# A change to a kernel

A Trainium2 kernel in Tile for eight cores. Each change is traced through the code before it is run; then its result is given, and at the end why.

## The inputs

From the reference program:

~~~python
kernel_name = 'mk_seq_preln_d2_jaxref_r8_6f1332'
~~~

The reference program's inputs, by name, type and shape, before any split over the cores:

~~~text
L0_attn_x: bfloat16 [16, 256, 128]
L0_attn_w_qkv: bfloat16 [384, 128]
L0_attn_w_o: bfloat16 [128, 128]
L0_ffn_wf: bfloat16 [128, 128]
L0_ffn_uf: bfloat16 [128, 128]
L0_ffn_bf: bfloat16 [128]
L0_ffn_wi: bfloat16 [128, 128]
L0_ffn_ui: bfloat16 [128, 128]
L0_ffn_bi: bfloat16 [128]
L0_ffn_wc: bfloat16 [128, 128]
L0_ffn_uc: bfloat16 [128, 128]
L0_ffn_bc: bfloat16 [128]
L0_ffn_wo: bfloat16 [128, 128]
L0_ffn_uo: bfloat16 [128, 128]
L0_ffn_bo: bfloat16 [128]
L0_ffn_in_c: bfloat16 [128]
L1_attn_Wq: bfloat16 [128, 128]
L1_attn_Wk: bfloat16 [128, 128]
L1_attn_Wv: bfloat16 [128, 128]
L1_attn_Wo: bfloat16 [128, 128]
L1_ffn_gate_w: bfloat16 [64, 128]
L1_ffn_gate_bias: bfloat16 [64]
L1_ffn_We_gate: bfloat16 [64, 128, 64]
L1_ffn_We_up: bfloat16 [64, 128, 64]
L1_ffn_We_down: bfloat16 [64, 64, 128]
L1_ffn_Ws_gate: bfloat16 [128, 64]
L1_ffn_Ws_up: bfloat16 [128, 64]
L1_ffn_Ws_down: bfloat16 [64, 128]
~~~

## The kernel

This version passes the check below. Parts that the changes do not touch are left out, as marked.

~~~python
import numpy as np
import concourse.bass as bass
from concourse import mybir
from concourse.masks import make_identity
F32, BF, FP = mybir.dt.float32, mybir.dt.bfloat16, mybir.dt.float16
AF, ALU, AX = mybir.ActivationFunctionType, mybir.AluOpType, mybir.AxisListType
GROUPS = [list(range(8))]
EPS = 1e-5
def input_shard_spec():
    return {}
def _positions():
    eps = float(np.finfo(np.float32).eps)
    idx = np.arange(256, dtype=np.float32)
    scale = (1.0 / (10000.0 ** (np.arange(0, 8, 2, dtype=np.float32) / 8) + eps)).astype(np.float32)
# ... lines 15 to 20 stand in the diff
    mm = nc.tensor.matmul
    with (
        tc.sbuf_pool(name="const", bufs=1) as cp,
        tc.sbuf_pool(name="work", bufs=1) as wp,
        tc.sbuf_pool(name="loop", bufs=3) as lp,
        tc.psum_pool(name="psum", bufs=1) as pp,
    ):
        def bank(k, shape, dt, name):
            return pp.tile(shape, dt, name=name, offset=2048 * k)
        def after(dma, inst, why):
            tc.add_manual_dep(
                dma.ins, inst.ins.name,
                mybir.DependencyInfo(mybir.DependencyClass.Sync, mybir.DependencyReason.DATA), reason=why,
            )
        with tc.manual_schedule(engines={mybir.EngineType.PE, mybir.EngineType.Activation, mybir.EngineType.DVE}):
            x = ins["L0_attn_x"]
            raw = cp.tile([128, 10, 128], BF, name="raw")
            W = {n: i for i, n in enumerate(("wv", "wo0", "wi", "wf", "wc", "ui", "uf", "uc", "wo", "uo"))}
            nc.scalar.dma_start(out=raw[:, 0, :], in_=ins["L0_attn_w_qkv"][256:384, :])
            nc.scalar.dma_start(out=raw[:, 1, :], in_=ins["L0_attn_w_o"][:, :])
            pid = nc.sync.partition_id()
            xo = cp.tile([128, 4, 128], BF, name="xo")
            xs = cp.tile([128, 4, 128], BF, name="xs")
            nc.sync.dma_start(
                out=xo[:].rearrange("p (b i) d -> p b (i d)", b=2),
                in_=x[bass.ds(pid * 2, 2), :, :].rearrange("b (p i) d -> p b (i d)", i=2),
            )
            for j in range(4):
                nc.sync.dma_start(out=xs[:, j, :], in_=x[4 * j : 4 * j + 4, bass.ds(pid * 32, 32), :])
            rows = cp.tile([1, 4, 128], BF, name="rows")
            for i, k in enumerate(("bi", "bf", "bc")):
                nc.sync.dma_start(out=rows[:, i, :], in_=ins["L0_ffn_" + k][:].unsqueeze(0))
            inc = cp.tile([128, 1], BF, name="inc")
            nc.sync.dma_start(out=inc[:], in_=ins["L0_ffn_in_c"][:].unsqueeze(1))
            for k in ("wo", "uo"):
                nc.sync.dma_start(out=raw[:, W[k], :], in_=ins["L0_ffn_" + k][:, :])
            gwr = cp.tile([64, 128], BF, name="gwr")
            nc.sync.dma_start(out=gwr[:], in_=ins["L1_ffn_gate_w"][:, :])
            nc.sync.dma_start(out=rows[:, 3, :], in_=ins["L0_ffn_bo"][:].unsqueeze(0))
            sqkvo = cp.tile([128, 4, 128], BF, name="sqkvo")
            for i, k in enumerate(("Wq", "Wk", "Wv", "Wo")):
                nc.sync.dma_start(out=sqkvo[:, i, :], in_=ins["L1_attn_" + k][:, :])
            gbias = cp.tile([128, 64], BF, name="gbias")
            nc.sync.dma_start(out=gbias[:], in_=ins["L1_ffn_gate_bias"][:].unsqueeze(0).broadcast_to([128, 64]))
            wsg = cp.tile([128, 2, 64], BF, name="wsg")
            nc.sync.dma_start(out=wsg[:, 0, :], in_=ins["L1_ffn_Ws_gate"][:, :])
            nc.sync.dma_start(out=wsg[:, 1, :], in_=ins["L1_ffn_Ws_up"][:, :])
            wsd = cp.tile([64, 128], BF, name="wsd")
            nc.sync.dma_start(out=wsd[:], in_=ins["L1_ffn_Ws_down"][:, :])
            epst = cp.tile([128, 1], F32, name="epst")
            nc.vector.memset(epst[:], EPS)
            warm = cp.tile([128, 2], F32, name="warm")
# ... lines 73 to 93 left out
            def rstd(rs, mv, sl, name):
                n = sl.stop - sl.start
                ve = wp.tile([128, n], F32, name="ve_" + name)
                nc.gpsimd.tensor_scalar(out=ve[:], in0=mv[:, sl, 1], scalar1=EPS, scalar2=1.0, op0=ALU.add, op1=ALU.mult)
                nc.gpsimd.tensor_tensor(rs[:, sl], ve[:], mhalf[:, 0:n], op=ALU.pow)
# ... lines 99 to 102 left out
            def center(dst, src, mv, rs, i):
                nc.vector.tensor_scalar(
                    out=dst, in0=src, scalar1=mv[:, i, 0:1], scalar2=rs[:, i : i + 1], op0=ALU.subtract, op1=ALU.mult
                )
            gp = bank(5, [128, 2], F32, "gp")
# ... lines 108 to 141 left out
            with tc.collective(replica_groups=GROUPS, shared_outs=[vall[:]], sems=1) as cc:
                (rs_,) = cc.sems
                cc.remote_dma_broadcast_einops(vall[:], umine[:], remote_sem=rs_, repeat="R p f -> S p R f")
# ... lines 145 to 219 left out
            wg = cp.tile([128, 64, 64], BF, name="wg")
            wu = cp.tile([128, 64, 64], BF, name="wu")
            wd = cp.tile([128, 16, 2, 128], BF, name="wd")
# ... lines 223 to 238 left out
            tri = cp.tile([128, 128], BF, name="tri")
# ... lines 240 to 294 left out
            PF = {
# ... lines 296 to 299 left out
            AFl = {
# ... lines 301 to 303 left out
            DF = {
# ... lines 305 to 308 left out
            def run(table, t):
                for f, *a in table.get(t, ()):
                    f(*a)
                    if f is f_ag:
                        rstd(rs2, mv2, slice(a[0], a[0] + 1), f"2{a[0]}")
            run(DF, -1)
            for t in range(16):
                gv = gview(t // 4)[:, t % 4, :, :]
                for s, n in enumerate(("ui", "uf", "uc")):
                    mm(gv[:, s, :], wT[n + "v"][:], pv[:, 0, :], start=False, stop=(t == 0), skip_group_check=True)
                    if t:
                        mm(gv[:, s, :], wT[n + "w"][:], pv[:, 1, :], start=False, stop=True, skip_group_check=True)
                run(PF, t)
                nc.scalar.activation(st[:, 0:3, :], gv[:, 0:3, :], AF.Tanh)
                run(AFl, t)
                pv = lp.tile([128, 2, 32], FP, name="pv", tag="pv")
                nc.vector.scalar_tensor_tensor(
                    out=pv[:], in0=st[:, 0:2, :], scalar=1.0, in1=st[:, 2:4, :], op0=ALU.add, op1=ALU.mult
                )
                if t < 15:
                    st = lp.tile([128, 4, 32], F32, name="st", tag="st")
                    nc.vector.scalar_tensor_tensor(
                        out=st[:, 3, :], in0=pv[:, 1, :], scalar=0.5, in1=pv[:, 0, :], op0=ALU.mult, op1=ALU.add
                    )
                run(DF, t)
            cT = wp.tile([128, 2, 8, 32], FP, name="cT")
            with tc.collective(replica_groups=GROUPS, shared_outs=[cT[:]], sems=1) as cc:
                (rs_,) = cc.sems
                cc.remote_dma_broadcast_einops(cT[:], pv[:], remote_sem=rs_, repeat="R p v f -> S p v R f")
# ... lines 338 to 340 left out
            x2 = wp.tile([128, 4, 128], F32, name="x2")
            h = wp.tile([128, 4, 128], F32, name="h")
            mv3 = wp.tile([128, 4, 2], F32, name="mv3")
            rs3 = wp.tile([128, 4], F32, name="rs3")
            xn3 = wp.tile([128, 4, 128], FP, name="xn3")
            xT3 = wp.tile([128, 2, 256], FP, name="xT3")
            qT = wp.tile([128, 2, 256], FP, name="qT")
            kM = wp.tile([128, 2, 4, 256], FP, name="kM")
            tp3, PQ, V = {}, {}, {}
            st3 = wp.tile([128, 4, 6], F32, name="st3")
            def A_hp(i):
                for v, n in enumerate(("uov", "uow")):
                    mm(hv(i), cTf[:, v, i % 2 : 256 : 2], wT[n][:], start=False, stop=(v == 1), skip_group_check=True)
            def A_h(i):
                return nc.scalar.activation(h[:, i, :], hv(i), AF.Tanh)
            def A_x2(i):
                nc.vector.tensor_add(x2[:, i, :], x1[:, i, :], h[:, i, :])
            def A_bn(i):
# ... lines 359 to 366 stand in the diff
                else:
                    PQ[b] = bank(6, [128, 512], F32, "pq1")
# ... lines 369 to 378 stand in the diff
                if eng == "a":
                    nc.scalar.copy(dst, tp3[b][:])
                else:
                    nc.vector.tensor_copy(dst, tp3[b][:])
            def A_qk(b):
                for w in (1, 0):
                    mm(PQ[b][:, 256 * w : 256 * w + 256], sqkvo[:, w, :], xT3[:, b, :], start=False, stop=True, skip_group_check=True)
            def A_vv(b):
# ... lines 387 to 394 stand in the diff
                else:
                    nc.vector.tensor_scalar(
                        out=kM[:, b, j, :], in0=PQ[b][:, 256:512], scalar1=kmask[:, j : j + 1], scalar2=None, op0=ALU.mult
                    )
            def A_v(b, eng):
                src = V[b][:].rearrange("p q (h d) -> p q h d", h=16)
                if eng == "a":
# ... lines 402 to 430 stand in the diff
                    O[b] = bank(7 - b, [128, 2, 16, 9], F32, f"O{b}")
                o = O[b]
                for a in range(2):
                    hh = 4 * (2 * gpair + a) + j
                    mm(o[:, 0, hh, :], P[u][:, a, 0:128], va[:, b, 0, hh, :], start=True, stop=True, skip_group_check=True)
                    mm(o[:, 1, hh, :], P[u][:, a, 128:256], va[:, b, 0, hh, :], start=True, stop=False, skip_group_check=True)
                    mm(o[:, 1, hh, :], P[u][:, a, 256:384], va[:, b, 1, hh, :], start=False, stop=True, skip_group_check=True)
            x3 = wp.tile([128, 4, 128], F32, name="x3")
            mv4 = wp.tile([128, 4, 2], F32, name="mv4")
            rs4 = wp.tile([128, 4], F32, name="rs4")
            xn4 = wp.tile([128, 4, 128], F32, name="xn4")
            xT4 = wp.tile([128, 4, 128], BF, name="xT4")
            xT4f = wp.tile([128, 4, 128], F32, name="xT4f")
            cwd = [nc.dram_tensor(f"cwd{b}", [64, 256], BF) for b in range(2)]
            cwb = [cp.tile([128, 16, 256], BF, name=f"cwb{b}") for b in range(2)]
            Q = [{}, {}]
            def tile1(b, name, shape, dt=F32):
                Q[b][name] = wp.tile(shape, dt, name=f"{name}{b}")
# ... lines 449 to 457 stand in the diff
                    rec[:].rearrange("p q h -> p (q h)").unsqueeze(2).broadcast_to([128, 32, 8]),
                )
            def p_tpo(b):
                Q[b]["tpo"] = bank(7 - b, [128, 2, 128], FP, f"tpo{b}")
                for q in range(2):
                    nc.tensor.transpose(Q[b]["tpo"][:, q, :], Q[b]["on"][:, q, :], idh[:])
            def p_onT(b, eng):
                dst = tile1(b, "onT", [128, 256], FP)[:]
                src = Q[b]["tpo"][:].rearrange("p q t -> p (q t)")
                if eng == "a":
                    nc.scalar.copy(dst, src)
                else:
                    nc.vector.tensor_copy(dst, src)
            def p_ao(b):
                Q[b]["ao"] = bank(7 - b, [128, 2, 128], F32, f"ao{b}")
                for q in range(2):
                    mm(Q[b]["ao"][:, q, :], Q[b]["onT"][:, q:256:2], sqkvo[:, 3, :], start=True, stop=True)
            def p_x3(b):
                nc.vector.tensor_add(x3[:, two(b), :], Q[b]["ao"][:], x2[:, two(b), :])
            def p_ln(b):
                st4 = tile1(b, "st4", [128, 2, 6])
                for q in range(2):
# ... lines 480 to 486 stand in the diff
            def p_tq(b):
                Q[b]["tq"] = bank(7 - b, [128, 2, 128], F32, f"tq{b}")
                for q in range(2):
                    nc.tensor.transpose(Q[b]["tq"][:, q, :], xn4[:, 2 * b + q, :], idf[:])
            def p_xTf(b):
                nc.vector.tensor_copy(xT4f[:, two(b), :], Q[b]["tq"][:])
            def p_xT(b, eng):
                if eng == "a":
                    nc.scalar.copy(xT4[:, two(b), :], Q[b]["tq"][:])
                else:
                    nc.vector.tensor_copy(xT4[:, two(b), :], Q[b]["tq"][:])
            def r_lg(b):
                Q[b]["lg"] = bank(7 - b, [128, 2, 64], F32, f"lg{b}")
                for q in range(2):
                    mm(Q[b]["lg"][:, q, :], xT4f[:, 2 * b + q, :], gwT[:], start=True, stop=True)
            def r_th(b):
                nc.scalar.activation(tile1(b, "th", [128, 2, 64])[:], Q[b]["lg"][:], AF.Tanh, scale=0.5)
            def r_sc(b):
                sc = tile1(b, "sc", [128, 2, 64])
                nc.vector.tensor_scalar(out=sc[:], in0=Q[b]["th"][:], scalar1=0.5, scalar2=0.5, op0=ALU.mult, op1=ALU.add)
                nc.vector.tensor_add(tile1(b, "sb", [128, 2, 64])[:], sc[:], gbias[:].unsqueeze(1).broadcast_to([128, 2, 64]))
            def r_max(b, q):
                if q == 0:
                    tile1(b, "m8", [128, 16, 8])
                for gq in range(8):
                    nc.vector.max(out=Q[b]["m8"][:, 8 * q + gq, :], in_=Q[b]["sb"][:, q, 8 * gq : 8 * gq + 8])
            def r_grp(b):
                m8 = Q[b]["m8"]
                gs = tile1(b, "gs", [128, 2, 8])
                nc.vector.tensor_add(gs[:].rearrange("p q g -> p (q g)"), m8[:, :, 0], m8[:, :, 1])
                g8 = tile1(b, "g8", [128, 2, 8])
                pen = tile1(b, "pen", [128, 2, 8])
# ... lines 519 to 524 left out
            def r_mk(b):
                nc.vector.tensor_tensor(
                    tile1(b, "mk", [128, 2, 64])[:].rearrange("p q (g e) -> p (q g) e", g=8),
                    Q[b]["sb"][:].rearrange("p q (g e) -> p (q g) e", g=8),
                    Q[b]["pen"][:].rearrange("p q g -> p (q g)").unsqueeze(2).broadcast_to([128, 16, 8]),
                    op=ALU.add,
                )
            def r_top(b):
                t8 = tile1(b, "t8", [128, 2, 8])
                mr = tile1(b, "mr", [128, 2, 64])
                mk = Q[b]["mk"]
                for q in range(2):
                    nc.vector.max(out=t8[:, q, :], in_=mk[:, q, :])
                for q in range(2):
                    nc.vector.match_replace(out=mr[:, q, :], in_to_replace=t8[:, q, :], in_values=mk[:, q, :], imm_value=1e30)
            def r_sel(b):
                wsel = tile1(b, "wsel", [128, 2, 64])
                ssum = tile1(b, "ssum", [128, 2])
                for q in range(2):
                    nc.vector.scalar_tensor_tensor(
                        out=wsel[:, q, :], in0=Q[b]["mr"][:, q, :], scalar=1e29, in1=Q[b]["sc"][:, q, :], op0=ALU.is_ge,
                        op1=ALU.mult, accum_out=ssum[:, q : q + 1],
                    )
            def r_sum(b):
                rsum = tile1(b, "rsum", [128, 2])
                nc.vector.tensor_scalar(out=rsum[:], in0=Q[b]["ssum"][:], scalar1=1e-20, scalar2=None, op0=ALU.add)
                nc.vector.reciprocal(rsum[:], rsum[:])
            def r_cw(b):
                cw = tile1(b, "cw", [128, 2, 64], BF)
                for q in range(2):
                    nc.vector.tensor_scalar(
                        out=cw[:, q, :], in0=Q[b]["wsel"][:, q, :], scalar1=Q[b]["rsum"][:, q : q + 1], scalar2=2.5,
                        op0=ALU.mult, op1=ALU.mult,
                    )
            def r_tcw(b):
                Q[b]["tcw"] = bank(7 - b, [64, 2, 128], BF, f"tcw{b}")
                for q in range(2):
                    nc.tensor.transpose(Q[b]["tcw"][:, q, :], Q[b]["cw"][:, q, :], idb[:])
            def r_out(b):
                cwT = tile1(b, "cwT", [64, 256], BF)
                nc.vector.tensor_copy(cwT[:], Q[b]["tcw"][:].rearrange("p q t -> p (q t)"))
                nc.sync.dma_start(out=cwd[b][:, :], in_=cwT[:])
                src = cwd[b][:, :].rearrange("(q e) t -> e q t", e=4)
                for c in range(2):
                    for e in range(4):
                        nc.sync.dma_start(
# ... lines 571 to 685 stand in the diff
                with tc.collective(replica_groups=GROUPS, shared_outs=[oall[b][:]], sems=1) as cc:
                    (rs_,) = cc.sems
                    cc.remote_dma_broadcast_einops(oall[b][:], om[:].rearrange("p q d -> p (q d)"), remote_sem=rs_, repeat="R p f -> S p R f")
                    cc.wait_inc(rs_, 16, acquire=[oall[b][:]])
# ... lines 690 to 745 stand in the diff
~~~

## The check

Each version is built for the chip and then run in the instruction-level simulator with its race detector on. The run must end, and the outputs must be finite and agree with the reference within bounds. A version can fail by a data race, a semaphore race, a deadlock, NaN or inf, wrong values, a read of memory that it has not written, or a refusal by the build. The simulator fills memory that was never written with NaN and refuses most reads of bytes that still belong to an earlier tile. Tile gives a tile its slot at its first write; tiles of one tag take their slots in the order in which the code first writes them, while other ready work may be reordered; a deadlock over slots is found when the kernel is built.

## Change 1, to the kernel above

~~~diff
--- before.py
+++ after.py
@@ -15,6 +15,73 @@
     ang = (idx[:, None] * scale[None, :]).astype(np.float32)
     pos = np.stack([np.sin(ang), np.cos(ang)], axis=-1).reshape(256, 8)
     return np.ascontiguousarray(np.tile(pos.T, (16, 1))).astype(np.float32)
+class Plan:
+    AFTER = {"PE": 190, "ACT": 110, "DVE": 100, "POOL": 100, "DMA": 60}
+    def __init__(self):
+        self.eng, self.dep, self.fn, self.bias = [], [], [], []
+        self.users, self.last = {}, {}
+    def op(self, eng, fn, deps=(), ps=(), bias=0):
+        k = len(self.eng)
+        dep = set(deps)
+        for t in ps:
+            dep |= t["war"]
+            t["users"].add(k)
+        self.eng.append(eng)
+        self.dep.append(dep)
+        self.fn.append(fn)
+        self.bias.append(bias)
+        return k
+    def tile(self, *banks):
+        war = set()
+        for b in banks:
+            war |= self.last[b]["users"] if b in self.last else set()
+        t = {"war": war, "users": set()}
+        for b in banks:
+            self.last[b] = t
+        return t
+    def run(self, emit=True):
+        n = len(self.eng)
+        best = [min(e.values()) for e in self.eng]
+        out = [[] for _ in range(n)]
+        for k in range(n):
+            for d in self.dep[k]:
+                out[d].append(k)
+        rank = [0] * n
+        for k in reversed(range(n)):
+            rank[k] = best[k] + max((rank[j] + 100 for j in out[k]), default=0) + self.bias[k]
+        missing = [len(d) for d in self.dep]
+        ready = [0] * n
+        free = {}
+        pend = {k for k in range(n) if missing[k] == 0}
+        start, end, chosen = {}, {}, {}
+        now = 0
+        while pend:
+            took = False
+            for k in sorted(pend, key=lambda k: (-rank[k], k)):
+                if ready[k] > now:
+                    continue
+                for e in sorted(self.eng[k], key=lambda e: self.eng[k][e]):
+                    if free.get(e, 0) <= now:
+                        start[k], end[k], chosen[k] = now, now + self.eng[k][e], e
+                        free[e] = end[k]
+                        pend.discard(k)
+                        for j in out[k]:
+                            missing[j] -= 1
+                            ready[j] = max(ready[j], end[k] + self.AFTER[e])
+                            if missing[j] == 0:
+                                pend.add(j)
+                        took = True
+                        break
+                if took:
+                    break
+            if not took:
+                times = [t for t in free.values() if t > now] + [ready[k] for k in pend if ready[k] > now]
+                now = min(times)
+        order = sorted(range(n), key=lambda k: (start[k], k))
+        if emit:
+            for k in order:
+                self.fn[k](chosen[k])
+        return order, start, end, chosen
 def kernel(tc, ins, outs):
     nc = tc.nc
     out = outs[0]
@@ -359,8 +426,6 @@
                 nc.vector.bn_stats(out=st3[:, i, :], in_=x2[:, i, :])
             def A_ag(i):
                 nc.vector.bn_aggr(out=mv3[:, i, :], in_=st3[:, i, :])
-                if i % 2:
-                    rstd(rs3, mv3, slice(i - 1, i + 1), f"3{i}")
             def A_pos(b):
                 if b == 0:
                     PQ[b] = bank(0, [128, 512], F32, "pq0")
@@ -369,10 +434,10 @@
                 for w in (1, 0):
                     mm(PQ[b][:, 256 * w : 256 * w + 256], idh[:], posT[:], start=(w == 1), stop=False, skip_group_check=True)
             def A_xn(i):
+                center(xn3[:, i, :], x2[:, i, :], mv3, rs3, i)
+            def A_tp(i):
                 if i % 2 == 0:
                     tp3[i // 2] = bank(6 + i // 2, [128, 2, 128], FP, f"tp3{i}")
-                center(xn3[:, i, :], x2[:, i, :], mv3, rs3, i)
-            def A_tp(i):
                 nc.tensor.transpose(tp3[i // 2][:, i % 2, :], xn3[:, i, :], idh[:])
             def A_xT(b, eng):
                 dst = xT3[:, b, :].rearrange("c (p i) -> c i p", i=2)
@@ -387,8 +452,11 @@
                 V[b] = bank(1 if b == 0 else 6, [128, 2, 128], F32, f"v{b}")
                 for q in range(2):
                     mm(V[b][:, q, :], xT3[:, b, 128 * q : 128 * q + 128], sqkvo[:, 2, :], start=True, stop=True, skip_group_check=True)
-            def A_q(b):
-                nc.vector.tensor_copy(qT[:, b, :], PQ[b][:, 0:256])
+            def A_q(b, eng):
+                if eng == "a":
+                    nc.scalar.copy(qT[:, b, :], PQ[b][:, 0:256])
+                else:
+                    nc.vector.tensor_copy(qT[:, b, :], PQ[b][:, 0:256])
             def A_k(b, j, eng):
                 if eng == "a":
                     nc.scalar.activation(kM[:, b, j, :], PQ[b][:, 256:512], AF.Copy, scale=kmask[:, j : j + 1])
@@ -402,29 +470,29 @@
                     nc.scalar.copy(va[:, b, :, :, 0:8], src)
                 else:
                     nc.vector.tensor_copy(va[:, b, :, :, 0:8], src)
+            sslot = [1, 2, 1, 2] + [(u + 2) % 3 for u in range(4, 16)]
             units = [(b, j, gpair) for b in range(2) for j in range(4) for gpair in range(2)]
             S, P, O = {}, {}, {}
             def B_s(u):
                 b, j, gpair = units[u]
-                S[u] = bank(2 * ((u + 1) % 3), [128, 2, 512], F32, f"S{u}")
+                S[u] = bank(2 * sslot[u], [128, 2, 512], F32, f"S{u}")
                 for c in range(2):
                     for a in range(2):
                         r = slice(32 * (2 * gpair + a), 32 * (2 * gpair + a) + 32)
                         cols, q0 = (slice(0, 256), 0) if c == 0 else (slice(256, 384), 128)
                         mm(S[u][:, a, cols], kM[r, b, j, 128 * c : 128 * c + 128], qT[r, b, q0:], start=True, stop=True)
             def B_e(u):
-                P[u] = lp.tile([128, 2, 384], BF, name="P", tag="P", bufs=6)
+                P[u] = lp.tile([128, 2, 384], BF, name="P", tag="P", bufs=12)
                 nc.scalar.activation(P[u][:], S[u][:, :, 0:384], AF.Exp, scale=float(128.0**-0.5))
-            def B_m(u):
-                for a in range(2):
-                    dg = P[u][:, a, :].rearrange("p (c q) -> p c q", c=3)[:, 0:3:2, :]
-                    if a:
-                        nc.gpsimd.affine_select(
-                            out=dg, in_=dg, pattern=[[0, 2], [1, 128]], compare_op=ALU.is_ge, fill=0.0, base=0,
-                            channel_multiplier=-1,
-                        )
-                    else:
-                        nc.vector.tensor_tensor(dg, dg, tri[:].unsqueeze(1).broadcast_to([128, 2, 128]), op=ALU.min)
+            def B_m(u, a, eng):
+                dg = P[u][:, a, :].rearrange("p (c q) -> p c q", c=3)[:, 0:3:2, :]
+                if eng == "POOL":
+                    nc.gpsimd.affine_select(
+                        out=dg, in_=dg, pattern=[[0, 2], [1, 128]], compare_op=ALU.is_ge, fill=0.0, base=0,
+                        channel_multiplier=-1,
+                    )
+                else:
+                    nc.vector.tensor_tensor(dg, dg, tri[:].unsqueeze(1).broadcast_to([128, 2, 128]), op=ALU.min)
             def B_o(u):
                 b, j, gpair = units[u]
                 if b not in O:
@@ -449,9 +517,10 @@
                 return Q[b][name]
             def two(b):
                 return slice(2 * b, 2 * b + 2)
+            def p_rec(b):
+                nc.vector.reciprocal(tile1(b, "rec", [128, 2, 16])[:], O[b][:, :, :, 8])
             def p_on(b):
-                rec = tile1(b, "rec", [128, 2, 16])
-                nc.vector.reciprocal(rec[:], O[b][:, :, :, 8])
+                rec = Q[b]["rec"]
                 nc.vector.tensor_mul(
                     tile1(b, "on", [128, 2, 128], FP)[:].rearrange("p q (h d) -> p (q h) d", d=8),
                     O[b][:].rearrange("p q h d -> p (q h) d")[:, :, 0:8],
@@ -480,7 +549,6 @@
                     nc.vector.bn_stats(out=st4[:, q, :], in_=x3[:, 2 * b + q, :])
                 for q in range(2):
                     nc.vector.bn_aggr(out=mv4[:, 2 * b + q, :], in_=st4[:, q, :])
-                rstd(rs4, mv4, two(b), f"4{b}")
             def p_xn(b):
                 for q in range(2):
                     center(xn4[:, 2 * b + q, :], x3[:, 2 * b + q, :], mv4, rs4, 2 * b + q)
@@ -571,115 +639,53 @@
                             out=cwb[b][32 * e : 32 * e + 32, 8 * c : 8 * c + 8, :],
                             in_=src[e, 8 * c : 8 * c + 8, :].unsqueeze(0).broadcast_to([32, 8, 256]),
                         )
-            A_pos(0)
-            for i in range(4):
-                A_hp(i)
-            h0 = A_h(0)
-            after(
-                nc.sync.dma_start(
-                    out=wd[:].rearrange("p q s h -> p q (s h)"),
-                    in_=ins["L1_ffn_We_down"][:, :, :].rearrange("(q e) (f s) h -> (e f) q (s h)", e=4, s=2),
-                ),
-                h0, "after the second exchange",
-            )
-            for i in range(1, 4):
-                A_h(i)
-            A_x2(0)
-            A_x2(1)
-            A_bn(0)
-            A_bn(1)
-            A_ag(0)
-            A_ag(1)
-            A_x2(2)
-            A_x2(3)
-            A_bn(2)
-            A_bn(3)
-            A_ag(2)
-            A_ag(3)
-            for i in range(2):
-                A_xn(i)
-                A_tp(i)
-            A_xT(0, "a")
-            A_qk(0)
-            A_k(0, 0, "a")
-            A_q(0)
-            B_s(0)
-            B_s(1)
-            A_vv(0)
-            A_k(0, 1, "v")
-            A_v(0, "v")
-            A_k(0, 2, "v")
-            A_k(0, 3, "v")
-            PF = {
-                0: [(A_tp, 2), (A_tp, 3), (A_pos, 1)], 2: [(A_qk, 1)], 7: [(A_vv, 1)],
-                10: [(p_tpo, 0)], 11: [(p_ao, 0)], 14: [(p_tq, 0)], 15: [(r_lg, 0)],
-            }
-            DF = {
-                -1: [(A_xn, 2), (A_xn, 3)], 1: [(A_xT, 1, "v")], 2: [(A_q, 1)], 3: [(A_k, 1, 0, "v")], 4: [(A_k, 1, 1, "v")],
-                5: [(A_k, 1, 2, "v")], 6: [(A_k, 1, 3, "v")], 7: [(A_v, 1, "v")],
-                9: [(p_on, 0)], 10: [(p_onT, 0, "v")], 11: [(p_x3, 0), (p_ln, 0)], 13: [(p_xn, 0)],
-                14: [(p_xTf, 0), (p_xT, 0, "v")],
-            }
-            run(DF, -1)
-            for u in range(16):
-                B_e(u)
-                if u + 2 < 16:
-                    B_s(u + 2)
-                run(PF, u)
-                run(DF, u)
-                B_m(u)
-                if u:
-                    B_o(u - 1)
             oall = [cp.tile([128, 8, 256], BF, name=f"oall{b}") for b in range(2)]
             T, T2, y = {}, {}, {}
             def xf(b):
                 return xT4[:, 2 * b : 2 * b + 2, :].rearrange("p a t -> p (a t)")
-            turn = [4]
-            def gu(n):
-                t = [bank((turn[0] + k) % 6, [128, n], F32, f"gu{turn[0] + k}") for k in range(2)]
-                turn[0] += 2
-                return t
-            def shared(b):
-                Gp, Up = gu(256)
-                mm(Gp[0:64, :], wsg[:, 0, :], xf(b), start=True, stop=True)
-                mm(Up[0:64, :], wsg[:, 1, :], xf(b), start=True, stop=True)
-                Ss = tile1(b, "Ss", [64, 256], BF)
-                nc.scalar.activation(Ss[:], Gp[0:64, :], AF.Silu)
-                Q[b]["Us"] = Up
-            def shared_t(b):
-                nc.vector.tensor_mul(tile1(b, "Ts", [64, 256], BF)[:], Q[b]["Us"][0:64, :], Q[b]["Ss"][:])
-            def shared_y(b):
-                y[b] = bank(7 - b, [128, 2, 128], F32, f"y{b}")
-                for q in range(2):
-                    mm(y[b][:, q, :], Q[b]["Ts"][:, q * 128 : q * 128 + 128], wsd[:], start=(q == 0), stop=False, skip_group_check=True)
-            SG, UU = {}, {}
-            def C_up(n):
+            SG, UU, GP, UP = {}, {}, {}, {}
+            gbank = {}
+            def X_gate(n, b, width):
+                GP[n] = bank(gbank[n][0], [128, width], F32, f"gp{n}")
+                C_mm(n, GP[n], wg, wsg[:, 0, :], b)
+            def X_up(n, b, width):
+                UP[n] = bank(gbank[n][1], [128, width], F32, f"up{n}")
+                C_mm(n, UP[n], wu, wsg[:, 1, :], b)
+            def C_mm(n, dst, w, ws, b):
+                if n >= 32:
+                    mm(dst[0:64, :], ws, xf(b), start=True, stop=True)
+                    return
+                wq = w[:, 4 * (n % 16) : 4 * (n % 16) + 4, :].rearrange("p e f -> p (e f)")
+                for k in range(2):
+                    mm(dst[:, 256 * k : 256 * k + 256], wq[:, k:256:2], xf(b), start=True, stop=True)
+            def C_silu(n):
+                SG[n] = lp.tile([128, 512], BF, name="Sg", tag="Sg", bufs=12)
+                nc.scalar.activation(SG[n][:], GP[n][:], AF.Silu)
+            def C_ev(n):
+                UU[n] = lp.tile([128, 512], BF, name="U", tag="U", bufs=12)
+                nc.scalar.copy(UU[n][:], UP[n][:])
+            def C_t(n, eng):
+                T[n] = lp.tile([128, 2, 256], BF, name="T", tag="T", bufs=24)
+                e = nc.gpsimd if eng == "POOL" else nc.vector
+                e.tensor_mul(T[n][:].rearrange("p k t -> p (k t)"), (UU[n] if n in UU else UP[n])[:], SG[n][:])
+            def C_w(n, eng):
                 b, i = divmod(n, 16)
-                Gp, Up = gu(512)
-                for w, dst in ((wg, Gp), (wu, Up)):
-                    wq = w[:, 4 * i : 4 * i + 4, :].rearrange("p e f -> p (e f)")
-                    for k in range(2):
-                        mm(dst[:, 256 * k : 256 * k + 256], wq[:, k:256:2], xf(b), start=True, stop=True)
-                SG[n] = lp.tile([128, 512], BF, name="Sg", tag="Sg", bufs=6)
-                nc.scalar.activation(SG[n][:], Gp[:], AF.Silu)
-                UU[n] = Up
-                if n in onact:
-                    UU[n] = lp.tile([128, 512], BF, name="U", tag="U", bufs=6)
-                    nc.scalar.copy(UU[n][:], Up[:])
-            def C_t(n):
-                T[n] = lp.tile([128, 2, 256], BF, name="T", tag="T", bufs=17)
-                eng = nc.gpsimd if n in onpool else nc.vector
-                eng.tensor_mul(T[n][:].rearrange("p k t -> p (k t)"), UU[n][:], SG[n][:])
-            def C_w(n):
-                b, i = divmod(n, 16)
-                T2[n] = lp.tile([128, 2, 256], BF, name="T2", tag="T2", bufs=10)
-                eng = nc.gpsimd if n % 2 == 0 and n < 31 else nc.vector
-                eng.tensor_mul(T2[n][:], T[n][:], cwb[b][:, i, :].unsqueeze(1).broadcast_to([128, 2, 256]))
+                T2[n] = lp.tile([128, 2, 256], BF, name="T2", tag="T2", bufs=20)
+                e = nc.gpsimd if eng == "POOL" else nc.vector
+                e.tensor_mul(T2[n][:], T[n][:], cwb[b][:, i, :].unsqueeze(1).broadcast_to([128, 2, 256]))
             def C_down(n):
                 b, i = divmod(n, 16)
                 for k in range(2):
                     for q in range(2):
                         mm(y[b][:, q, :], T2[n][:, k, q * 128 : q * 128 + 128], wd[:, i, k, :], start=False, stop=(i == 15 and k == 1), skip_group_check=True)
+            def shared_silu(b):
+                nc.scalar.activation(tile1(b, "Ss", [64, 256], BF)[:], GP[32 + b][0:64, :], AF.Silu)
+            def shared_t(b):
+                nc.vector.tensor_mul(tile1(b, "Ts", [64, 256], BF)[:], UP[32 + b][0:64, :], Q[b]["Ss"][:])
+            def shared_y(b):
+                y[b] = bank(7 - b, [128, 2, 128], F32, f"y{b}")
+                for q in range(2):
+                    mm(y[b][:, q, :], Q[b]["Ts"][:, q * 128 : q * 128 + 128], wsd[:], start=(q == 0), stop=False, skip_group_check=True)
             def store(b):
                 om = wp.tile([128, 2, 128], BF, name=f"om{b}")
                 nc.vector.tensor_add(om[:], y[b][:], x3[:, 2 * b : 2 * b + 2, :])
@@ -690,56 +696,128 @@
                 nc.sync.dma_start(
                     out=out[:, :, :].rearrange("(r b) (p i) d -> b p r (i d)", b=2, i=2)[b], in_=oall[b][:]
                 )
-            onact = {n for n in range(32) if n % 8 in (0, 2, 4, 6, 7)}
-            onpool = {0, 2, 4, 6, 8}
-            PF = {
-                3: [(r_tcw, 0)], 4: [(shared_y, 0)], 5: [(p_tq, 1)], 6: [(r_lg, 1)],
-                12: [(r_tcw, 1)], 14: [(shared, 1)], 16: [(shared_y, 1)],
-            }
-            AFl = {5: [(p_xT, 1, "a")], 6: [(r_th, 1)]}
-            DF = {
-                -1: [(r_sc, 0), (r_max, 0, 0), (r_max, 0, 1), (p_on, 1)],
-                0: [(r_grp, 0), (shared_t, 0), (r_mk, 0)], 1: [(r_top, 0)], 2: [(r_sel, 0), (r_sum, 0), (r_cw, 0), (p_x3, 1)],
-                3: [(r_out, 0), (p_ln, 1)], 4: [(p_xn, 1)], 5: [(p_xTf, 1)], 7: [(r_sc, 1), (r_max, 1, 0)],
-                8: [(r_max, 1, 1), (r_grp, 1)], 9: [(r_mk, 1), (r_top, 1)], 10: [(r_sel, 1), (r_sum, 1)],
-                11: [(r_cw, 1)], 12: [(r_out, 1)], 15: [(shared_t, 1)],
-            }
-            shared(0)
-            r_th(0)
-            B_o(15)
-            run(DF, -1)
-            nw = nd = 0
-            for n in range(32):
-                C_up(n)
-                if n == 2:
-                    p_tpo(1)
-                    p_onT(1, "a")
-                    p_ao(1)
-                run(PF, n)
-                run(AFl, n)
-                if n == 2:
-                    run(DF, 0)
-                    C_t(0)
-                    run(DF, 1)
-                    C_t(1)
-                if n >= 2:
-                    run(DF, n)
-                    C_t(n)
-                wt = max(0, min(n - 1, -(-(n - 9) * 32 // 22)))
-                while nw < wt:
-                    C_w(nw)
-                    nw += 1
-                while nd < wt - 5:
-                    C_down(nd)
-                    nd += 1
-                    if nd == 16:
-                        store(0)
-            while nd < 32:
-                if nw < 32:
-                    C_w(nw)
-                    nw += 1
-                C_down(nd)
-                nd += 1
-                if nd == 16:
-                    store(0)
-            store(1)
+            pl = Plan()
+            op, tile = pl.op, pl.tile
+            def first_h():
+                i = A_h(0)
+                after(
+                    nc.sync.dma_start(
+                        out=wd[:].rearrange("p q s h -> p q (s h)"),
+                        in_=ins["L1_ffn_We_down"][:, :, :].rearrange("(q e) (f s) h -> (e f) q (s h)", e=4, s=2),
+                    ),
+                    i, "after the second exchange",
+                )
+            hpt = [tile(4), tile(5)]
+            hpo = [[op({"PE": 214}, lambda e, i=i: A_hp(i), ps=[hpt[i // 2]]) for i in (2 * b, 2 * b + 1)] for b in range(2)]
+            x2o, rso = [], []
+            for i in range(4):
+                ho = op({"ACT": 158}, (lambda e: first_h()) if i == 0 else (lambda e, i=i: A_h(i)), hpo[i // 2], [hpt[i // 2]])
+                xo_ = op({"DVE": 202}, lambda e, i=i: A_x2(i), [ho])
+                x2o.append(xo_)
+            for b in range(2):
+                bn = [op({"DVE": 202}, lambda e, i=i: A_bn(i), [x2o[i]]) for i in (2 * b, 2 * b + 1)]
+                ag = [op({"DVE": 75}, lambda e, i=2 * b + q: A_ag(i), [bn[q]]) for q in range(2)]
+                rso.append(op({"POOL": 975}, lambda e, b=b: rstd(rs3, mv3, two(b), f"3{b}"), ag))
+            kmo, qo, vo, So, Eo, Mo, Oo = {}, {}, {}, {}, {}, {}, {}
+            pqt, O_t = [tile(0), None], [None, None]
+            def qkv(b):
+                tpt = tile(6 + b)
+                if b == 1:
+                    pqt[1] = tile(6)
+                po = op({"PE": 430}, lambda e: A_pos(b), ps=[pqt[b]])
+                xn = [op({"DVE": 256}, lambda e, i=i: A_xn(i), [rso[b]]) for i in (2 * b, 2 * b + 1)]
+                tp = [op({"PE": 107}, lambda e, i=2 * b + q: A_tp(i), [xn[q]] + ([] if q == 0 else [xn[0]]), [tpt]) for q in range(2)]
+                xt = op({"ACT": 264} if b == 0 else {"DVE": 331}, lambda e: A_xT(b, "a" if e == "ACT" else "v"), tp, [tpt])
+                qk = op({"PE": 430}, lambda e: A_qk(b), [xt, po], [pqt[b]])
+                for j in range(4):
+                    en = {"ACT": 358} if (b, j) in ((0, 0),) else {"DVE": 392}
+                    kmo[b, j] = op(en, lambda e, j=j: A_k(b, j, "a" if e == "ACT" else "v"), [qk], [pqt[b]])
+                qo[b] = op({"DVE": 331}, lambda e: A_q(b, "v"), [qk], [pqt[b]])
+                vt_ = tile(1) if b == 0 else tile(6)
+                vv = op({"PE": 216}, lambda e: A_vv(b), [xt], [vt_])
+                vo[b] = op({"DVE": 331}, lambda e: A_v(b, "v"), [vv], [vt_])
+            qkv(0)
+            qkv(1)
+            O_t[0] = tile(7)
+            vlast = 0
+            for u in range(16):
+                b, j, gpair = units[u]
+                k = sslot[u]
+                st_ = tile(2 * k, 2 * k + 1)
+                So[u] = op({"PE": 420}, lambda e, u=u: B_s(u), [kmo[b, j], qo[b]] + ([So[u - 1]] if u else []), [st_])
+                Eo[u] = op({"ACT": 691}, lambda e, u=u: B_e(u), [So[u]] + ([Eo[u - 1]] if u else []), [st_])
+                ms = [op({"DVE": 202, "POOL": 351}, lambda e, u=u, a=a: B_m(u, a, e), [Eo[u]]) for a in range(2)]
+                if u == 8:
+                    O_t[1] = tile(6)
+                Oo[u] = op({"PE": 250}, lambda e, u=u: B_o(u), ms + [vo[b]], [O_t[b]])
+            load = op({"ACT": 1377}, lambda e: nc.scalar.activation(warm[:, 0:1], epst[:], AF.Silu), [Eo[15]])
+            xTo, cwo = [], []
+            def post(b):
+                B = 7 - b
+                rec = op({"DVE": 265}, lambda e: p_rec(b), [Oo[u] for u in range(8 * b, 8 * b + 8)], [O_t[b]])
+                on = op({"DVE": 335}, lambda e: p_on(b), [rec], [O_t[b]])
+                t = tile(B)
+                tp = op({"PE": 216}, lambda e: p_tpo(b), [on], [t])
+                onT = op({"DVE": 198} if b == 0 else {"DVE": 198, "ACT": 264}, lambda e: p_onT(b, "a" if e == "ACT" else "v"), [tp], [t])
+                t = tile(B)
+                ao = op({"PE": 216}, lambda e: p_ao(b), [onT], [t])
+                x3o = op({"DVE": 335}, lambda e: p_x3(b), [ao, x2o[2 * b], x2o[2 * b + 1]], [t])
+                ln = op({"DVE": 560}, lambda e: p_ln(b), [x3o])
+                rs = op({"POOL": 975}, lambda e: rstd(rs4, mv4, two(b), f"4{b}"), [ln])
+                xn = op({"DVE": 512}, lambda e: p_xn(b), [rs])
+                t = tile(B)
+                tq = op({"PE": 430}, lambda e: p_tq(b), [xn], [t])
+                xTo.append(op({"DVE": 331, "ACT": 264} if b else {"DVE": 331}, lambda e: p_xT(b, "a" if e == "ACT" else "v"), [tq], [t]))
+                xTf = op({"DVE": 331}, lambda e: p_xTf(b), [tq], [t])
+                t = tile(B)
+                lg = op({"PE": 430}, lambda e: r_lg(b), [xTf], [t])
+                th = op({"ACT": 158}, lambda e: r_th(b), [lg], [t])
+                sc = op({"DVE": 460}, lambda e: r_sc(b), [th])
+                m0 = op({"DVE": 616}, lambda e: r_max(b, 0), [sc])
+                m1 = op({"DVE": 616}, lambda e: r_max(b, 1), [m0])
+                gr = op({"DVE": 700}, lambda e: r_grp(b), [m1])
+                mk = op({"DVE": 202}, lambda e: r_mk(b), [gr])
+                tp8 = op({"DVE": 540}, lambda e: r_top(b), [mk])
+                sel = op({"DVE": 270}, lambda e: r_sel(b), [tp8])
+                sm = op({"DVE": 280}, lambda e: r_sum(b), [sel])
+                cw = op({"DVE": 326}, lambda e: r_cw(b), [sm])
+                t = tile(B)
+                tc_ = op({"PE": 216}, lambda e: r_tcw(b), [cw], [t])
+                ou = op({"DVE": 198}, lambda e: r_out(b), [tc_], [t])
+                d = op({"DMA": 4300}, lambda e: None, [ou])
+                cwo.append([d, op({"DMA": 1500}, lambda e: None, [d])])
+            post(0)
+            post(1)
+            onact = {n for n in range(32) if n % 8 in (0, 2, 4, 6)}
+            seq = [32] + list(range(16)) + [33] + list(range(16, 32))
+            To, Wo_ = {}, {}
+            nb = 4
+            sy = [None, None]
+            yt = [None, None]
+            dn = []
+            for n in seq:
+                sh = n >= 32
+                b = n - 32 if sh else n // 16
+                gbank[n] = (nb % 6, (nb + 1) % 6)
+                gt, ut = tile(nb % 6), tile((nb + 1) % 6)
+                nb += 2
+                w = 256 if sh else 512
+                g_ = op({"PE": 130 if sh else 264}, lambda e, n=n, b=b, w=w: X_gate(n, b, w), [xTo[b]], [gt])
+                u_ = op({"PE": 130 if sh else 264}, lambda e, n=n, b=b, w=w: X_up(n, b, w), [xTo[b]], [ut])
+                if sh:
+                    si = op({"ACT": 264}, lambda e, b=b: shared_silu(b), [g_, load], [gt])
+                    ts = op({"DVE": 335}, lambda e, b=b: shared_t(b), [si, u_], [ut])
+                    yt[b] = tile(7 - b)
+                    sy[b] = op({"PE": 140}, lambda e, b=b: shared_y(b), [ts], [yt[b]])
+                    continue
+                si = op({"ACT": 478}, lambda e, n=n: C_silu(n), [g_, load], [gt])
+                if n in onact:
+                    ev = op({"ACT": 478}, lambda e, n=n: C_ev(n), [u_], [ut])
+                    To[n] = op({"DVE": 335} if n > 10 else {"DVE": 335, "POOL": 1107}, lambda e, n=n: C_t(n, e), [si, ev])
+                else:
+                    To[n] = op({"DVE": 602}, lambda e, n=n: C_t(n, e), [si, u_], [ut])
+                Wo_[n] = op({"DVE": 335, "POOL": 1107}, lambda e, n=n: C_w(n, e), [To[n], cwo[b][(n % 16) // 8]])
+            for b in range(2):
+                ds = [op({"PE": 264}, lambda e, n=n: C_down(n), [Wo_[n], sy[b]], [yt[b]]) for n in range(16 * b, 16 * b + 16)]
+                op({"DVE": 335}, lambda e, b=b: store(b), ds, [yt[b]])
+            pl.run()
~~~

### Trace

1. The hunks in order.
 - `Plan`: a pure-Python list scheduler; `tile(*banks)` copies the last holder's users into `war`; `run` calls the functions in start order.
 - `A_ag` and `p_ln` lose their `rstd` calls; `A_xn`/`A_tp` move the `tp3` allocation (banks 6, 7).
 - `A_q` gains an engine; `sslot` changes the S bank pairs; tag P goes 6→12.
 - `B_m` is split per `a`; `p_rec` is split from `p_on`.
 - The hand-ordered A/B loop goes. The gate/up/T/T2 functions are rewritten, with tags Sg, U 6→12, T 17→24, T2 10→20.
 - The final loop becomes `op(...)` calls and `pl.run()`.

2. Does emission order honour the dependencies? A node joins `pend` only when `missing` is 0, and `ready[j] = max(ready[j], end[k] + AFTER)`, so a dependent starts strictly later and `sorted(..., (start[k], k))` puts it later. Time advances to the next free or ready time, so the loop ends. The dependencies are integers pointing backwards, so no cycle exists. Emission is one function at a time, so multi-matmul groups stay whole.

3. `tile()` copies users at call time. Are any added afterwards, and so missed?
 - `tile(6)` for `pqt[1]` is made after `qkv(0)` has added tp, tp, xt to `tpt`.
 - `vt_ = tile(6)` in `qkv(1)` follows po, qk, four A_k and A_q.
 - `O_t[1] = tile(6)` at u=8 follows vv and A_v; `O_t[0] = tile(7)` follows tp and xt of b=1.
 - In `post`, each `t = tile(B)` follows the reader of the previous one; for tq, both `p_xT` and `p_xTf` are registered before lg. `yt[b] = tile(7 - b)` comes after tcw and `r_out`.
 None is missed.

4. S banks. u=0 uses pair 2,3; u=1 uses 4,5 (war: the two `hpt`); u=2 uses 2,3 (war E0); u=3 uses 4,5; u=4 uses 0,1 (war: `pqt[0]` with all A_k and A_q, and V0 with A_v). Then 5→2,3, 6→4,5, and at the end 13→0,1, 14→2,3, 15→4,5. The first gates: n=32 on banks 4,5 (war S15), n=0 on 0,1, n=1 on 2,3, n=2 on 4,5 after shared_silu and shared_t. The definition of `hv` is left out; `hpt` claims banks 4 and 5, and no printed line contradicts that.

5. `tp3[b]` is created in the even `A_tp`, but the odd one depends only on xn[0] and xn[1]. Can the odd run first and raise KeyError? The even is ready no later; both have the same outgoing edges, hence equal rank; the tie goes to lower k, and both need PE. `key=lambda k: (-rank[k], k)` closes this.

6. Other dictionary state. `P[u]` is written in B_e before B_m and B_o. `O[b]` is created by whichever B_o comes first. `GP[n]`/`UP[n]` precede silu, ev and t through g_ and u_. For even n, `ev` is a dependency of C_t, so `n in UU` holds; for odd n UP is read on DVE only. `Q[b]["rec"]` follows `p_rec`. `rstd(rs3, ...)` precedes xn through `rso[b]`, `rstd(rs4, ...)` precedes `p_xn` through `rs`. The names `ve_30`, `ve_31`, `ve_40`, `ve_41` are distinct.

7. Lambdas. Inside `qkv` and `post`, `b` is a parameter; in loops i, u, a, n are bound as defaults, and A_k binds `j=j`. The engine string reaches B_m, C_t and C_w as "POOL" or "DVE", which they test, and "ACT" is mapped to "a". No closure is stale.

8. Engine legality. Can GpSimd meet PSUM? C_t on POOL is offered only for even n ≤ 10, reading `UU` and `SG` in SBUF; C_w reads T and cwb in SBUF; affine_select works on P. The Trainium skill's PSUM page bars GpSimd from PSUM, and no such operand appears.

9. Accumulation. `shared_y` has start at q=0 only and precedes every C_down through `sy[b]`. C_down(15) carries stop but may come before C_down(14) if that W ran on POOL. Does that break the sum? The PSUM page says `last_mm` behaves as flag 0x0, so later adds still accumulate; `skip_group_check=True` is on each. Store waits for all 16 `ds`. In B_o each accumulating pair is adjacent, so another head's start on that bank clears bits only of finished groups. A_pos starts w=1, then A_qk adds, with no other user of the bank between.

10. Slots, which the plan does not model. P has 12: E(12) needs one earlier P released. E's are chained at 691+110, so E(12) starts about 9.6 µs after E(0); B_o(0) needs only masks, A_v(0) and bank 7, and lies on the top-ranked path to `post(0)`. It is emitted well before.

11. T has 24, written by C_t and released by C_w, which needs cwb. Could DVE hold C_t number 25 ahead of the first C_w? Let E7 end at time 0. E15 ends near 6.4 µs, the Silu load near 7.9. ACT then spends 478·3 per pair of n, about 717 per tile, so the 25th T comes no earlier than about 25 µs. Router 0: the rec-to-th chain is about 7 µs after B_o(7), th near 8 µs, sc to `r_out` about 5.5, DMA 4.3; W(0) is near 18 µs, perhaps 22 with DVE contention. POOL is then free and takes one W per 1107: W(7) near 30 µs against the 32nd T at 30 µs or later, with DVE adding W's of its own. It holds by estimate, though not by a wide margin.

12. Sg has 12: silu(n) needs an older C_t emitted. Odd C_t's free a PSUM bank and so rank high; even ones may lag, but 12 tiles take 8.6 µs of ACT while DVE has idle time between chained router steps. U behaves alike, holding only even n. T2 has 20: C_down follows W at 264 ns on the PE; for b=1, `sy[1]` waits for bank 6, and b=1 W's wait for the same router, so 20 unreleased is unlikely.

13. Space. Added: P 9216, Sg 6144, U 6144, T 7168, T2 10240, total 38912 bytes per partition. The five tags come to 88064. Printed large tiles (wg, wu, wd, cwb, oall, raw, kM and the 2 KiB F32 tiles) add roughly 75 KiB. That is near 165 KiB of about 208; the unprinted tiles cannot be summed, but much room remains.

14. Collectives. Each `store` is one function with its own `oall[b]` and semaphore; the plan has no per-core input, so all cores emit the same order. `first_h` keeps the `after` edge on the wd load.

15. Weighing. Bank order, names and flags close on printed lines. The riskiest new access is the T slot reuse after 24 tiles, closed only by the estimated order of C_w on POOL before the 25th C_t; a build-time slot deadlock is the main remaining danger, space the second. The version is expected to pass.

Verdict before the run: it passes the check (chance of passing: 75 in 100).

### Result

The version deadlocked.

~~~text
concourse.bass_interp.DeadlockException: Deadlock detected!
Tile T_1495 (needed by I-1496, InstTensorTensor from kernel.py::670) is waiting for a slot of tag 'T' (without tag= or offset=, a tile's tag is its name) of pool 'loop' (bufs=24); all of that tag's slots are held by T_1109, T_1117, T_1129, T_1136, T_1168, T_1192, T_1254, T_1313, T_1331, T_1343, T_1367, T_1379, T_1387, T_1396, T_1403, T_1408, T_1423, T_1433, T_1445, T_1455, T_1462, T_1470, T_1478, T_1487.
If the tiles on a line above must be live at the same time, raise bufs= for their tag or give some of them another tag.
Core 0, ins I-1498, InstTensorTensor from kernel.py::670 deadlocked waiting for instruction I-1496, InstTensorTensor from kernel.py::670 to start in instruction I-1498
Core 0, ins I-1506, InstTensorTensor from kernel.py::675 deadlocked waiting for instruction I-1498, InstTensorTensor from kernel.py::670 to start in instruction I-1506
Core 0, ins I-1508, InstTensorTensor from kernel.py::675 deadlocked waiting for instruction I-1506, InstTensorTensor from kernel.py::675 to start in instruction I-1508
Core 0, ins I-1509, InstMatmult from kernel.py::680 deadlocked waiting for instruction I-1506, InstTensorTensor from kernel.py::675 to complete in instruction I-1509
Core 0, ins I-1510, InstMatmult from kernel.py::680 deadlocked waiting for instruction I-1506, InstTensorTensor from kernel.py::675 to complete in instruction I-1510
Core 0, ins I-1510, InstMatmult from kernel.py::680 deadlocked waiting for instruction I-1509, InstMatmult from kernel.py::680 to start in instruction I-1510
Core 0, ins I-1511, InstMatmult from kernel.py::680 deadlocked waiting for instruction I-1509, InstMatmult from kernel.py::680 to start in instruction I-1511
Core 0, ins I-1512, InstMatmult from kernel.py::680 deadlocked waiting for
~~~

## Trying a fix

The message says that I-1496, the `C_t` multiply at line 670, wants tile T_1495 while 24 tiles hold all slots of tag T. I-1498 (670) waits for I-1496 to start, and I-1506, the `C_w` multiply at 675, waits for I-1498; the list is cut. A T slot is freed only by its `C_w`, so a freeing `C_w` stands behind the 25th `C_t`. `Plan` orders the users of PSUM banks through `ps`, as dependencies, but nothing counts loop slots: `To[n]` has no edge to any `C_w`. Step 15 named this danger and step 11 estimated it away. A repair must place a release ahead of each allocation past the limit. Raising T alone leaves P, Sg, U and T2 to timing, so the plan counts all five and emits in pick order, as its counts assume.

~~~diff
--- before.py
+++ after.py
@@ -20,6 +20,7 @@
     def __init__(self):
         self.eng, self.dep, self.fn, self.bias = [], [], [], []
+        self.take, self.drop = [], []
         self.users, self.last = {}, {}
-    def op(self, eng, fn, deps=(), ps=(), bias=0):
+    def op(self, eng, fn, deps=(), ps=(), bias=0, take=None, drop=()):
         k = len(self.eng)
         dep = set(deps)
@@ -31,4 +32,6 @@
         self.fn.append(fn)
         self.bias.append(bias)
+        self.take.append(take)
+        self.drop.append(drop)
         return k
     def tile(self, *banks):
@@ -55,9 +58,10 @@
         pend = {k for k in range(n) if missing[k] == 0}
         start, end, chosen = {}, {}, {}
+        left = {"P": 12, "Sg": 12, "U": 12, "T": 24, "T2": 20}
         now = 0
         while pend:
             took = False
             for k in sorted(pend, key=lambda k: (-rank[k], k)):
-                if ready[k] > now:
+                if ready[k] > now or (self.take[k] and left[self.take[k]] == 0):
                     continue
                 for e in sorted(self.eng[k], key=lambda e: self.eng[k][e]):
@@ -66,4 +70,8 @@
                         free[e] = end[k]
                         pend.discard(k)
+                        if self.take[k]:
+                            left[self.take[k]] -= 1
+                        for s in self.drop[k]:
+                            left[s] += 1
                         for j in out[k]:
                             missing[j] -= 1
@@ -78,5 +86,5 @@
                 times = [t for t in free.values() if t > now] + [ready[k] for k in pend if ready[k] > now]
                 now = min(times)
-        order = sorted(range(n), key=lambda k: (start[k], k))
+        order = list(start)
         if emit:
             for k in order:
@@ -746,9 +754,9 @@
                 st_ = tile(2 * k, 2 * k + 1)
                 So[u] = op({"PE": 420}, lambda e, u=u: B_s(u), [kmo[b, j], qo[b]] + ([So[u - 1]] if u else []), [st_])
-                Eo[u] = op({"ACT": 691}, lambda e, u=u: B_e(u), [So[u]] + ([Eo[u - 1]] if u else []), [st_])
+                Eo[u] = op({"ACT": 691}, lambda e, u=u: B_e(u), [So[u]] + ([Eo[u - 1]] if u else []), [st_], take="P")
                 ms = [op({"DVE": 202, "POOL": 351}, lambda e, u=u, a=a: B_m(u, a, e), [Eo[u]]) for a in range(2)]
                 if u == 8:
                     O_t[1] = tile(6)
-                Oo[u] = op({"PE": 250}, lambda e, u=u: B_o(u), ms + [vo[b]], [O_t[b]])
+                Oo[u] = op({"PE": 250}, lambda e, u=u: B_o(u), ms + [vo[b]], [O_t[b]], drop=("P",))
             load = op({"ACT": 1377}, lambda e: nc.scalar.activation(warm[:, 0:1], epst[:], AF.Silu), [Eo[15]])
             xTo, cwo = [], []
@@ -811,13 +819,13 @@
                     sy[b] = op({"PE": 140}, lambda e, b=b: shared_y(b), [ts], [yt[b]])
                     continue
-                si = op({"ACT": 478}, lambda e, n=n: C_silu(n), [g_, load], [gt])
+                si = op({"ACT": 478}, lambda e, n=n: C_silu(n), [g_, load], [gt], take="Sg")
                 if n in onact:
-                    ev = op({"ACT": 478}, lambda e, n=n: C_ev(n), [u_], [ut])
-                    To[n] = op({"DVE": 335} if n > 10 else {"DVE": 335, "POOL": 1107}, lambda e, n=n: C_t(n, e), [si, ev])
-                else:
-                    To[n] = op({"DVE": 602}, lambda e, n=n: C_t(n, e), [si, u_], [ut])
-                Wo_[n] = op({"DVE": 335, "POOL": 1107}, lambda e, n=n: C_w(n, e), [To[n], cwo[b][(n % 16) // 8]])
+                    ev = op({"ACT": 478}, lambda e, n=n: C_ev(n), [u_], [ut], take="U")
+                    To[n] = op({"DVE": 335} if n > 10 else {"DVE": 335, "POOL": 1107}, lambda e, n=n: C_t(n, e), [si, ev], take="T", drop=("Sg", "U"))
+                else:
+                    To[n] = op({"DVE": 602}, lambda e, n=n: C_t(n, e), [si, u_], [ut], take="T", drop=("Sg",))
+                Wo_[n] = op({"DVE": 335, "POOL": 1107}, lambda e, n=n: C_w(n, e), [To[n], cwo[b][(n % 16) // 8]], take="T2", drop=("T",))
             for b in range(2):
-                ds = [op({"PE": 264}, lambda e, n=n: C_down(n), [Wo_[n], sy[b]], [yt[b]]) for n in range(16 * b, 16 * b + 16)]
+                ds = [op({"PE": 264}, lambda e, n=n: C_down(n), [Wo_[n], sy[b]], [yt[b]], drop=("T2",)) for n in range(16 * b, 16 * b + 16)]
                 op({"DVE": 335}, lambda e, b=b: store(b), ds, [yt[b]])
             pl.run()
~~~

Every allocation past a tag's count is now emitted after the last use of an older tile, so the emitted order itself offers a way through all slots. No space is added. The routers and the shared path take none of the five slots, so the planner should not run out of eligible work; if it did, `min(times)` would raise. Pick order still follows every edge. A race or value fault hidden by the deadlock is the remaining risk, and a modest one. Chance of passing: 83 in 100.

The patched version passed the check.

The run confirms that the emitted order now passes the build and the check; the patched version was not run on a chip. The patch cures the fault for the check and gives up picking ready work while its count is full. The message proves 24 held tiles, not "the 25th `C_t`". "A repair must" is too strong: `bufs=32` would hold all T tiles. The counts for P, Sg, U and T2 are not proven separately. `left` repeats the `bufs=` numbers, which have to change together.

## Why change 1 failed

The deciding rule is the check's slot rule: a new tile needs a free slot of its tag, and an engine whose order `manual_schedule` fixes cannot pass a blocked write to reach the release behind it. Before the change the hand-written loop ran `C_w` up to `wt` after each `C_t`, so at most 11 T tiles were live, under its `bufs=17`. The planner replaced that pacing with ranks and durations alone.

On a chip. The build stops while the instructions are being ordered, so no program exists and nothing reaches a chip.

The trace in hindsight. Step 11 went wrong, and it decided the forecast. It closed "It holds by estimate, though not by a wide margin" after setting W(7) "near 30 µs against the 32nd T at 30 µs or later", a tie by its own numbers. It also leaned on "DVE adding W's of its own". That is weak support: by the sort key `-rank[k]`, DVE takes a `C_w` only when no higher-ranked ready work that it can run is waiting, and POOL is planned at 1107 per `C_w`. The printed test was structural: no dependency in the `To[n]` lines ties a `C_t` to an earlier `Wo_`, while 32 T tiles share 24 slots.

Steps 10 and 12 treated P, Sg, U and T2 in the same way, by timing. The patched version counts them too; no run shows any of them stuck. Step 15 did name the T slot reuse as the riskiest access, but let the estimate close it.

The tag sums of step 13 (38912 and 88064 bytes) recount correctly, but its "roughly 75 KiB" does not: the printed tiles that it lists come to 66048 bytes, 64.5 KiB, which makes about 150 KiB with the tags instead of 165. That leaves more room, so the slip did not affect the forecast.

To carry over. When a planner fixes an engine's order, look for what bounds the live tiles of each pool tag: a dependency tying each new tile to the last reader of an old one, a count of free slots kept in the planner, or a count of live tiles along the emitted order itself. Where none of these is at hand and the tag has more tiles than slots, a time estimate, least of all a near tie, does not close the question.
